# Layer-norm statistics buffer: record width, initial fill and ordering of the fill on the Vector engine

A Trainium2 kernel in raw Bass, reviewed for correctness before it was run.

## The reference

~~~python
import numpy as np
import jax
import jax.numpy as jnp
def _softmax(x, axis=-1):
    return jax.nn.softmax(x, axis=axis)
def _gelu(x):
    return jax.nn.gelu(x, approximate=True)
def _silu(x):
    return jax.nn.silu(x)
def _sigmoid(x):
    return jax.nn.sigmoid(x)
def _layernorm(x, axis=-1, eps=1e-05):
    m = jnp.mean(x, axis=axis, keepdims=True)
    v = jnp.var(x, axis=axis, keepdims=True)
    return (x - m) / jnp.sqrt(v + eps)
def _scatter_add(tgt, idx, src, axis=0):
    return tgt.at[idx].add(src)
def _segment_sum(src, seg, n):
    return jax.ops.segment_sum(src, seg, n)
kernel_name = 'mk_sandwich_d1_jaxref_r8_b83e02'
def setup_inputs(seed: int=0):
    np.random.seed(seed)
    _w = jnp.asarray
    def _L0_attn_setup():
        import jax, jax.numpy as jnp
        import numpy as np
        DIM = 128
        HEADS = 1
        HDIM = DIM // HEADS
        INNER = 16
        B, L = (2, 512)
        ROPE_BASE = 32.0
        def _apply_rope(x, pos, base):
            d = x.shape[-1]
            inv_freq = base ** (-jnp.arange(0, d, 2, dtype=jnp.float32) / d)
            ang = pos[:, None].astype(jnp.float32) * inv_freq
            emb = jnp.concatenate([ang, ang], axis=-1)
            cos = jnp.cos(emb)[None, :, None, :].astype(x.dtype)
            sin = jnp.sin(emb)[None, :, None, :].astype(x.dtype)
            x1, x2 = (x[..., :d // 2], x[..., d // 2:])
            rot = jnp.concatenate([-x2, x1], axis=-1)
            return x * cos + rot * sin
        key = jax.random.key(seed)
        ks = jax.random.split(key, 7)
        hidden_states = jax.random.normal(ks[0], (B, L, DIM), dtype=jnp.float32)
        Wq = jax.random.normal(ks[1], (DIM, DIM), dtype=jnp.float32) * 0.02
        Wk = jax.random.normal(ks[2], (DIM, DIM), dtype=jnp.float32) * 0.02
        fc1_w = jax.random.normal(ks[3], (INNER, 1), dtype=jnp.float32) * 0.1
        fc1_b = jax.random.normal(ks[4], (INNER,), dtype=jnp.float32) * 0.1
        fc2_w = jax.random.normal(ks[5], (DIM, INNER), dtype=jnp.float32) * 0.1
        fc2_b = jax.random.normal(ks[6], (DIM,), dtype=jnp.float32) * 0.1
        return {'hidden_states': hidden_states, 'Wq': Wq, 'Wk': Wk, 'fc1_w': fc1_w, 'fc1_b': fc1_b, 'fc2_w': fc2_w, 'fc2_b': fc2_b}
    _L0_attn_in = _L0_attn_setup()
    def _L0_ffn_setup():
        import jax, jax.numpy as jnp
        import numpy as np
        B, S, D, O, H, E, K = (4, 128, 128, 128, 256, 16, 4)
        key = jax.random.key(seed)
        ks = jax.random.split(key, 8)
        x = jax.random.normal(ks[0], (B, S, D), dtype=jnp.float32)
        w_gate = jax.random.normal(ks[1], (D, E), dtype=jnp.float32) * 0.01
        w_noise = jnp.zeros((D, E), dtype=jnp.float32)
        W1 = jax.random.normal(ks[2], (E, D, H), dtype=jnp.float32) * (1.0 / np.sqrt(D))
        b1 = jnp.zeros((E, H), dtype=jnp.float32)
        W2 = jax.random.normal(ks[3], (E, H, O), dtype=jnp.float32) * (1.0 / np.sqrt(H))
        b2 = jnp.zeros((E, O), dtype=jnp.float32)
        return {'x': x, 'w_gate': w_gate, 'w_noise': w_noise, 'W1': W1, 'b1': b1, 'W2': W2, 'b2': b2}
    _L0_ffn_in = _L0_ffn_setup()
    _d = {'L0_attn_hidden_states': _L0_attn_in['hidden_states'], 'L0_attn_Wq': _L0_attn_in['Wq'], 'L0_attn_Wk': _L0_attn_in['Wk'], 'L0_attn_fc1_w': _L0_attn_in['fc1_w'], 'L0_attn_fc1_b': _L0_attn_in['fc1_b'], 'L0_attn_fc2_w': _L0_attn_in['fc2_w'], 'L0_attn_fc2_b': _L0_attn_in['fc2_b'], 'L0_ffn_w_gate': _L0_ffn_in['w_gate'], 'L0_ffn_w_noise': _L0_ffn_in['w_noise'], 'L0_ffn_W1': _L0_ffn_in['W1'], 'L0_ffn_b1': _L0_ffn_in['b1'], 'L0_ffn_W2': _L0_ffn_in['W2'], 'L0_ffn_b2': _L0_ffn_in['b2']}
    _x0 = _d['L0_attn_hidden_states']
    _d['L0_attn_hidden_states'] = jax.random.normal(jax.random.fold_in(jax.random.key(seed), 1), (2, 2048, 128), dtype=_x0.dtype)
    del _x0
    return _d
def reference(L0_attn_hidden_states, L0_attn_Wq, L0_attn_Wk, L0_attn_fc1_w, L0_attn_fc1_b, L0_attn_fc2_w, L0_attn_fc2_b, L0_ffn_w_gate, L0_ffn_w_noise, L0_ffn_W1, L0_ffn_b1, L0_ffn_W2, L0_ffn_b2):
    def _L0_attn_ref(hidden_states, Wq, Wk, fc1_w, fc1_b, fc2_w, fc2_b):
        import jax, jax.numpy as jnp
        import numpy as np
        DIM = 128
        HEADS = 1
        HDIM = DIM // HEADS
        INNER = 16
        B, L = (2, 512)
        ROPE_BASE = 32.0
        def _apply_rope(x, pos, base):
            d = x.shape[-1]
            inv_freq = base ** (-jnp.arange(0, d, 2, dtype=jnp.float32) / d)
            ang = pos[:, None].astype(jnp.float32) * inv_freq
            emb = jnp.concatenate([ang, ang], axis=-1)
            cos = jnp.cos(emb)[None, :, None, :].astype(x.dtype)
            sin = jnp.sin(emb)[None, :, None, :].astype(x.dtype)
            x1, x2 = (x[..., :d // 2], x[..., d // 2:])
            rot = jnp.concatenate([-x2, x1], axis=-1)
            return x * cos + rot * sin
        b, l, _ = hidden_states.shape
        q = (hidden_states @ Wq.T).reshape(b, l, HEADS, HDIM).astype(jnp.bfloat16)
        k = (hidden_states @ Wk.T).reshape(b, l, HEADS, HDIM).astype(jnp.bfloat16)
        pos = jnp.arange(l)
        q = _apply_rope(q, pos, ROPE_BASE)
        k = _apply_rope(k, pos, ROPE_BASE)
        scores = jnp.einsum('bqhd,bkhd->bhqk', q.astype(jnp.float32), k.astype(jnp.float32)) / HDIM ** 0.5
        causal = jnp.tril(jnp.ones((l, l), dtype=bool))
        exp_qk = jnp.where(causal[None, None], jnp.exp(scores), 0.0)
        o = jnp.swapaxes(exp_qk.sum(axis=-1), 1, 2)
        o = jax.nn.relu(o @ fc1_w.T + fc1_b)
        return o @ fc2_w.T + fc2_b
    def _L0_ffn_ref(x, w_gate, w_noise, W1, b1, W2, b2):
        import jax, jax.numpy as jnp
        import numpy as np
        B, S, D, O, H, E, K = (4, 128, 128, 128, 256, 16, 4)
        logits = jnp.zeros((x.shape[0], x.shape[1], E), dtype=x.dtype).at[..., 1].set(100.0)
        top_vals, top_idx = jax.lax.top_k(logits, K)
        gates_k = jax.nn.softmax(top_vals, axis=-1)
        gates = jnp.einsum('bske,bsk->bse', jax.nn.one_hot(top_idx, E, dtype=x.dtype), gates_k)
        h = jax.nn.relu(jnp.einsum('bsd,edh->ebsh', x, W1) + b1[:, None, None, :])
        y = jnp.einsum('ebsh,eho->ebso', h, W2) + b2[:, None, None, :]
        out = jnp.einsum('ebso,bse->bso', y, gates)
        return out
    x = L0_attn_hidden_states
    x = x + _layernorm(_L0_attn_ref(_layernorm(x, axis=-1), L0_attn_Wq, L0_attn_Wk, L0_attn_fc1_w, L0_attn_fc1_b, L0_attn_fc2_w, L0_attn_fc2_b), axis=-1)
    x = x + _layernorm(_L0_ffn_ref(_layernorm(x, axis=-1), L0_ffn_w_gate, L0_ffn_w_noise, L0_ffn_W1, L0_ffn_b1, L0_ffn_W2, L0_ffn_b2), axis=-1)
    return x
_drawn_inputs = setup_inputs
def setup_inputs(seed=0):
    import zlib
    import numpy as np
    out = dict(_drawn_inputs(seed))
    spreads = {'L0_ffn_w_noise': (0.0, 0.1), 'L0_ffn_b1': (0.0, 0.1), 'L0_ffn_b2': (0.0, 0.1)}
    factors = {}
    for name, (base, spread) in spreads.items():
        noise = np.random.default_rng([zlib.crc32(name.encode()), seed]).standard_normal(out[name].shape)
        drawn = base * np.exp(spread * noise) if base else spread * noise
        out[name] = jnp.asarray(drawn.astype(out[name].dtype))
    for name, factor in factors.items():
        out[name] = (out[name] * factor).astype(out[name].dtype)
    return out
~~~

## The kernel before

This version failed with a data race:

~~~text
RaceCondition: Single-core race (core 0)
WRITE(stats) without proper synchronization with prior op WRITE(stats) which is DVE instruction #5, but this WRITE is only synchronized with DVE instructions through #0.
Prior Instruction I-569 : DVE Memset out=[dt.float32@stats_set:[[1536, 128], [1, 1536]]] mode=Const constant=0 
Current Instruction I-570 : DVE Memset out=[dt.float32@stats_set+8:[[1536, 128], [12, 128]]] mode=Const constant=984073644 
~~~

~~~python
import concourse.bass as bass
from concourse import mybir
from contextlib import ExitStack
F32 = mybir.dt.float32
BF16 = mybir.dt.bfloat16
ALU = mybir.AluOpType
ACT = mybir.ActivationFunctionType
P = 128
TILES = 4
GROUP = TILES * P
HALF = P // 2
INNER = 16
ROWS = INNER + 1
BLOCK = 32
HIDDEN = 256
HC = HIDDEN // P
EXPERT = 1
EPS = 1e-5
MASKED = -1e30
SEGMENT = 1024
PER_SEG = SEGMENT // GROUP
FRONTS = [(0, 0, 2), (0, 2, 2), (1, 0, 4), (4, 0, 4), (5, 0, 4), (2, 0, 4), (6, 0, 4), (3, 0, 4), (7, 0, 4)]
BACKS = [(0, 0, 4), (1, 0, 4), (4, 0, 4), (5, 0, 4), (2, 0, 4), (6, 0, 4), (3, 0, 4), (7, 0, 2), (7, 2, 2)]
SCALED_COLS = ()
SCALED_QK = ()
PE_SWAP = ()
HALVED = (0,)
STEPS = """
mask.0 repeat.0 load_x.6 load_x.4 load_wqk.0 load_x.3 stat1.6 var1.6 load_x.5 stat1.4 eps1.6.P rstd1.6 blank.7 wqk.0
load_x.1 var1.4 +wqk.0.A eps1.4.D load_x.8 stat1.3 norm1.6.A rstd1.4 var1.3 load_x.2 norm1.4.D blank.7 tr1.6 stat1.1
eps1.3.P tr1.4 load_table.2 rstd1.3 +tr1.6.A stat1.5 +tr1.4.A blank.1 q.6 stat1.8 load_table.3 norm1.3.P var1.5 k.6
stat1.2 +q.6.A load_table.1 k.4 eps1.5.D +k.6.A var1.8 rstd1.5 var1.2 load_fc.0 eps1.8.D var1.1 swap.6 cos.6.D q.4
+k.4.A load_b1.0 load_x.7 eps1.2.P norm1.5.A rstd1.8 tr1.3 +q.4.D load_table.0.0 fc.0 swap.4 cos.4.D +tr1.3.A tr1.5
load_table.0.1 fcmean.0 norm1.8.P k.3 load_w1.0 +tr1.5.A stat1.7 +fc.0 load_w2.0 rstd1.2 q.3 sin.6.D load_x.0 +k.3.A
load_b2.0 eps1.1.P var1.7 rope.6.D +q.3.A blank.2 tr1.8 eps1.7.D swap.3 rstd1.1 w1.0 w2mean.0 cos.3.D scores.5.0.1
scores.5.1.1 +tr1.8.A q.5 rstd1.7 +w1.0.D stat1.0 exp.5.0.1 w2.0 norm1.1.D q.8 var1.0 norm1.7.P +q.5.D b2mean.0
exp.5.1.1 scores.5.3.1 +q.8.A tr1.1 eps1.0.D sin.3.D scores.5.2.1 exp.5.3.1 tr1.7 rstd1.0 +tr1.1.D exp.5.2.1 rope.3.D
blank.1 q.1 +tr1.7.A sin.4.D b2.0 scores.2.0.0 scores.2.2.0 q.7 exp.2.0.0 norm1.0.P +q.1.D exp.2.2.0 rope.4.D
scores.2.1.0 k.1 +q.7.D b2split.0 exp.2.1.0 scores.2.3.0 +k.1.A scores.3.0.0 exp.2.3.0 swap.1 k.8 cos.1.D exp.3.0.0
sum.2 b2rows.0 scores.5.2.0 +k.8.D tr1.0 scores.3.3.0 exp.5.2.0 +tr1.0.D swap.8 hT.2 cos.8.D k.0 +hT.2 norm1.2.D
scores.5.3.0 exp.3.3.0 q.0 sin.1.D +k.0.D fc2.2 rope.1.P exp.5.3.0 +q.0.D swap.0 scores.5.1.0 part3.2 stat3.2.D k.7
cos.0.P exp.5.1.0 scores.5.0.0 +k.7.D tr1.2 eps3.2.P exp.5.0.0 sin.8.D scores.3.1.0 swap.7 k.5 +tr1.2.D rstd3.2
exp.3.1.0 sum.5 scores.3.2.0 sin.0.D +k.5.A k.2 rope.8.D exp.3.2.0 swap.5 cos.7.D hT.5 scores.7.0.1 +k.2.A rope.0.D
scores.7.1.1 sin.7.D exp.7.0.1 q.2 sum.3 +hT.5 cos.5.P x1.2 exp.7.1.1 scores.0.0.0 hT.3 fc2.5 +q.2.D exp.0.0.0 +hT.3
scores.0.1.0 stat4.2 scores.8.3.0 swap.2 exp.0.1.0 fc2.3 rope.7.P part3.5 stat3.5.D exp.8.3.0 scores.8.2.0 var4.2
exp.8.2.0 scores.8.2.1 part3.3 stat3.3.D eps4.2.P exp.8.2.1 rstd4.2 scores.7.1.0 sin.5.D exp.7.1.0 eps3.3.D sin.2.D
scores.8.3.1 norm4.2.D exp.8.3.1 scores.0.2.0 eps3.5.D rstd3.3 cos.2.D trz.2 exp.0.2.0 rope.5.D scores.0.3.0
scores.7.0.0 sum.8 exp.0.3.0 +trz.2.D rstd3.5 hT.8 exp.7.0.0 x1.3 scores.6.1.1 rope.2.P h1.2 +hT.8 x1.5 exp.6.1.1
scores.4.2.1 h0.2 stat4.3 exp.4.2.1 scores.4.0.1 fc2.8 +h1.2.A sum.7 +h0.2.D exp.4.0.1 scores.4.1.0 stat3.8.A hT.7
var4.3 scores.4.2.0 exp.4.1.0 sum.0 eps4.3.D y.2 stat4.5 rstd4.3 exp.4.2.0 eps3.8.D var4.5 rstd3.8 norm4.3.D +hT.7
eps4.5.D hT.0 x1.8 scores.1.0.0 rstd4.5 +hT.0 scores.1.1.0 part5.2 stat5.2.D exp.1.0.0 trz.3 fc2.0 norm4.5.P exp.1.1.0
stat4.8 scores.1.3.0 +trz.3.A var4.8 eps5.2.D part3.0 stat3.0.D eps4.8.P scores.6.0.1 rstd5.2 exp.1.3.0 trz.5 h1.3
+trz.5.D rstd4.8 exp.6.0.1 scores.1.2.0 out.2 eps3.0.P +h1.3.A h0.3 rstd3.0 exp.1.2.0 norm4.8.D scores.4.1.1 store.2
fc2.7 x1.0 exp.4.1.1 trz.8 +h0.3.A scores.6.2.0 scores.6.3.0 sum.1 +trz.8.A part3.7 stat3.7.D exp.6.2.0 y.3 stat4.0
eps3.7.P rstd3.7 exp.6.3.0 var4.0 x1.7 eps4.0.P hT.1 rstd4.0 h0.8 part5.3 stat5.3.D +hT.1 scores.6.2.1 +h0.8.A
scores.6.0.0 norm4.0.P exp.6.2.1 fc2.1 stat4.7 var4.7 exp.6.0.0 eps5.3.P h1.8 eps4.7.D part3.1 stat3.1.D rstd5.3 trz.0
scores.6.1.0 +h1.8.A +trz.0.A rstd4.7 scores.6.3.1 out.3 exp.6.1.0 h0.5 eps3.1.D norm4.7.D h1.0 store.3 exp.6.3.1
rstd3.1 +h0.5.D y.8 +h1.0.A sum.6 x1.1 hT.6 scores.4.3.1 +hT.6 trz.7 scores.4.3.0 part5.8 stat5.8.D exp.4.3.1 h0.0
exp.4.3.0 stat4.1 eps5.8.P rstd5.8 fc2.6 var4.1 +trz.7.A +h0.0.A out.8 eps4.1.P scores.4.0.0 rstd4.1 part3.6 stat3.6.D
h1.7 store.8 exp.4.0.0 y.0 +h1.7.A eps3.6.P sum.4 norm4.1.A rstd3.6 hT.4 h1.5 x1.6 +hT.4 stat5.0.A trz.1 stat4.6 fc2.4
+h1.5.A eps5.0.P rstd5.0 +trz.1.A var4.6 h0.7 stat3.4.A eps4.6.D h1.1 rstd4.6 out.0 +h0.7.A +h1.1.A eps3.4.P norm4.6.D
h0.1 store.0 rstd3.4 trz.6 +h0.1.D y.7 +trz.6.A x1.4 h0.6 stat5.7.A stat4.4 y.1 eps5.7.P +h0.6.A rstd5.7 var4.4
eps4.4.P out.7 rstd4.4 store.7 y.5 stat5.1.A norm4.4.D eps5.1.D rstd5.1 trz.4 part5.5 stat5.5.D h1.6 +trz.4.A out.1
h0.4 +h1.6.A eps5.5.P rstd5.5 h1.4 +h0.4.D store.1 out.5 y.6 +h1.4.A store.5 y.4 stat5.6.A eps5.6.D rstd5.6 stat5.4.A
out.6 eps5.4.P rstd5.4 store.6 out.4 store.4
"""
LETTER = {"A": "act", "D": "dve", "P": "pool"}
FRONT_STEPS = {"spread", "pswap", "stat1", "var1", "eps1", "rstd1", "norm1", "tr1", "q", "k", "cos", "sin", "rope"}
def read_steps():
    order = []
    for word in STEPS.split():
        name, *numbers = word.split(".")
        who = LETTER[numbers.pop()] if numbers[-1] in LETTER else None
        order.append((name, tuple(int(v) for v in numbers), who))
    return order
class Waits:
    def __init__(self):
        self.passed = {}
    def until(self, engine, sem, count):
        if self.passed.get((engine, sem), 0) < count:
            engine.wait_ge(sem, count)
            self.passed[engine, sem] = count
WAITS = Waits()
class Signal:
    def __init__(self, ctx, nc, name, order, owner):
        self.sems, self.place, counts = {}, {}, {}
        for step, unit, who in order:
            if step == name:
                who = who or owner
                counts[who] = counts.get(who, 0) + 1
                self.place[unit] = (who, counts[who])
        for who in counts:
            self.sems[who] = ctx.enter_context(nc.semaphore(f"{name}_{who}"))
    def done(self, instruction, *unit):
        instruction.then_inc(self.sems[self.place[unit][0]], 1)
    def wait(self, engine, *unit):
        who, count = self.place[unit]
        WAITS.until(engine, self.sems[who], count)
    def wait_all(self, engine, units):
        last = {}
        for unit in units:
            who, count = self.place[unit]
            last[who] = max(last.get(who, 0), count)
        for who, count in last.items():
            WAITS.until(engine, self.sems[who], count)
class Banks:
    def __init__(self, tensors, users, emptied):
        self.tensors, self.users, self.emptied = tensors, users, emptied
    def of(self, name, *unit):
        return self.tensors[self.users.index((name, unit)) % len(self.tensors)]
    def free(self, engine, name, *unit):
        before = self.users.index((name, unit)) - len(self.tensors)
        if before >= 0:
            who, n = self.users[before]
            for signal in self.emptied(who, *n):
                signal.wait(engine, *n)
def segments(gb):
    return -(-(gb + 1) // PER_SEG)
def build(nc, x, tables, wqk_t, fc1_wb, fc2_wb, w1, b1, w2, b2, out):
    batch, length, dim = x.shape
    n_groups = batch * length // GROUP
    per_batch = length // GROUP
    order = read_steps()
    WAITS.passed.clear()
    scale_qk = 1.0 / float(dim) ** 0.5
    x_v = x.rearrange("b (g j p) d -> (b g) p j d", j=TILES, p=P)
    out_v = out.rearrange("b (g j p) d -> (b g) p j d", j=TILES, p=P)
    with ExitStack() as ctx:
        def sb(name, shape, dt):
            return ctx.enter_context(nc.sbuf_tensor(name, shape, dt))
        def sem(name):
            return ctx.enter_context(nc.semaphore("s_" + name))
        ident = sb("ident", [P, P], F32)
        center = sb("center", [P, P], F32)
        repeat = sb("repeat", [P, P], F32)
        ident_b = sb("ident_b", [P, P], BF16)
        later = sb("later", [P, P], BF16)
        shift = sb("shift", [P, P], BF16)
        ones_b = sb("ones_b", [P, P], BF16)
        blank = sb("blank", [P, GROUP], BF16)
        half_neg = sb("half_neg", [P, TILES], F32)
        table = sb("table", [P, 2, length], BF16)
        wqk_f = sb("wqk_f", [P, 2, P], F32)
        wqk = sb("wqk", [P, 2, P], F32)
        w1_f = sb("w1_f", [P, HIDDEN], F32)
        w1_c = sb("w1_c", [P, HIDDEN], F32)
        w2_f = sb("w2_f", [P, HC, P], F32)
        w2_c = sb("w2_c", [P, HC, P], F32)
        fc_f = sb("fc_f", [ROWS, 2 + P], F32)
        fc1 = sb("fc1", [P, 2], F32)
        fc2 = sb("fc2", [P, TILES, P], F32)
        b1_s = sb("b1_s", [P, HC], F32)
        b2_f = sb("b2_f", [P, P], F32)
        b2_r = sb("b2_r", [P, 3, P], F32)
        b2_h = sb("b2_h", [P, 2, P], BF16)
        b2_s = sb("b2_s", [P, P], BF16)
        means = sb("means", [P, 4], F32)
        spare = sb("spare", [P, HC, P], F32)
        x_s = sb("x_s", [P, n_groups, TILES, P], F32)
        rows_n = sb("rows_n", [P, n_groups, TILES, P], F32)
        cols_n = sb("cols_n", [P, n_groups, GROUP], F32)
        qk = sb("qk", [P, n_groups, 2, GROUP], BF16)
        qk_swap = sb("qk_swap", [P, n_groups, 2, GROUP], BF16)
        qk_r = sb("qk_r", [P, n_groups, 2, GROUP], BF16)
        x1 = sb("x1", [P, n_groups, TILES, P], F32)
        hid = sb("hid", [P, n_groups, HC, GROUP], F32)
        sums = sb("sums", [P, n_groups, 2, TILES], F32)
        osum = sb("osum", [P, n_groups, TILES, BLOCK], F32)
        h1T = sb("h1T", [P, len(BACKS), P], F32)
        stats = sb("stats", [P, n_groups, 4, TILES, 12], F32)
        mv = sb("mv", [P, n_groups, 4, TILES, 2], F32)
        ve = sb("ve", [P, n_groups, 4, TILES], F32)
        rstd = sb("rstd", [P, n_groups, 4, TILES], F32)
        score = [ctx.enter_context(nc.psum_tensor(f"score{i}", [P, SEGMENT], F32)) for i in range(2)]
        ring = [ctx.enter_context(nc.psum_tensor(f"ring{i}", [P, GROUP], F32)) for i in range(2)]
        net = [ctx.enter_context(nc.psum_tensor(f"net{i}", [P, TILES, P], F32)) for i in range(2)]
        l_x = [sem(f"x{n}") for n in range(len(FRONTS))]
        l_table = [sem(f"table{c}") for c in range(per_batch)]
        l_half = [sem(f"half{c}") for c in range(per_batch)]
        l_swap = [sem(f"swapped{n}") for n in range(len(FRONTS))]
        l_wqk, l_fc, l_w1, l_b1, l_w2, l_b2, l_out = (sem(n) for n in ["wqk", "fc", "w1", "b1", "w2", "b2", "out"])
        s_blank, s_ident, s_center, s_mask, s_repeat = (sem(n) for n in ["blank", "ident", "center", "mask", "repeat"])
        s_shift = sem("shift")
        s_zero_b2, s_zero_fc, s_split = sem("zero_b2"), sem("zero_fc"), sem("split")
        def signal(name, owner):
            return Signal(ctx, nc, name, order, owner)
        made = {n: signal(n, "pe") for n in ["tr1", "q", "k", "scores", "hT", "fc2", "trz", "h0", "h1", "y",
                                             "wqk", "w1", "fc", "spread", "pswap"]}
        taken = {n: signal("+" + n, "act") for n in ["tr1", "q", "k", "hT", "trz", "h0", "h1", "wqk", "w1", "fc"]}
        parts = {k: signal(f"stat{k}", "dve") for k in (1, 3, 4, 5)}
        var = {1: signal("var1", "dve"), 3: parts[3], 4: signal("var4", "dve"), 5: parts[5]}
        stat_part = {k: signal(f"part{k}", "dve") for k in (3, 5)}
        eps = {k: signal(f"eps{k}", "dve") for k in (1, 3, 4, 5)}
        ready = {k: signal(f"rstd{k}", "pool") for k in (1, 3, 4, 5)}
        normed = {k: signal(f"norm{k}", "dve") for k in (1, 4)}
        cosine, sine, roped = signal("cos", "dve"), signal("sin", "dve"), signal("rope", "dve")
        exps, summed = signal("exp", "act"), signal("sum", "dve")
        x1_done, out_done = signal("x1", "dve"), signal("out", "dve")
        mean_fc, mean_w2, w2_done = signal("fcmean", "act"), signal("w2mean", "act"), signal("w2", "act")
        mean_b2, b2_mid, b2_split, b2_done = (signal(n, w) for n, w in [("b2mean", "act"), ("b2", "act"),
                                                                       ("b2split", "pool"), ("b2rows", "dve")])
        slot = {1: 0, 3: 1, 4: 2, 5: 3}
        on_pe = [(name, unit) for name, unit, who in order]
        rings = Banks(ring, [u for u in on_pe if u[0] in ("tr1", "q", "k", "pswap", "hT", "trz", "h0", "h1")],
                      lambda name, n: [sine if name == "pswap" else taken[name]])
        def net_emptied(name, n):
            if name == "spread":
                return [taken["tr1"]] if n in SCALED_COLS else [taken["q"], taken["k"]]
            return [{"fc2": x1_done, "y": out_done}.get(name) or taken[name]]
        nets = Banks(net, [u for u in on_pe if u[0] in ("fc2", "y", "wqk", "w1", "fc", "spread")], net_emptied)
        scores = Banks(score, [u for u in on_pe if u[0] == "scores"], lambda name, *unit: [exps])
        front_of = {(g, j): n for n, (g, j0, tiles) in enumerate(FRONTS) for j in range(j0, j0 + tiles)}
        def unit_of(name, n):
            g, j0, tiles = (FRONTS if name in FRONT_STEPS else BACKS)[n]
            return g, j0, tiles, slice(j0, j0 + tiles), slice(j0 * P, (j0 + tiles) * P)
        def keys_of(g, j, s):
            gb = g % per_batch
            return [(c, GROUP if c < gb else (j + 1) * P) for c in range(s * PER_SEG, min(gb + 1, (s + 1) * PER_SEG))]
        block = ctx.enter_context(nc.Block())
        @block.sync
        def _(eng):
            for name, (n, *rest), who in order:
                if name == "load_x":
                    g, j0, tiles = FRONTS[n]
                    eng.dma_start(x_s[:, g, j0:j0 + tiles], x_v[g][:, j0:j0 + tiles]).then_inc(l_x[n], 16)
                elif name == "load_table":
                    c, done = slice(n * GROUP, (n + 1) * GROUP), l_table[n]
                    if rest:
                        c, done = slice(n * GROUP + rest[0] * 2 * P, n * GROUP + (rest[0] + 1) * 2 * P), [l_half, l_table][rest[0]][n]
                    eng.dma_start(table[:, :, c], tables[:, :, c]).then_inc(done, 16)
                elif name == "load_wqk":
                    eng.dma_start(wqk_f[:, :, :], wqk_t).then_inc(l_wqk, 16)
                elif name == "load_fc":
                    eng.dma_start(fc_f[:, 2:2 + P], fc2_wb).then_inc(l_fc, 16)
                    eng.dma_start(fc_f[:, 0:2], fc1_wb).then_inc(l_fc, 16)
                elif name == "load_w1":
                    eng.dma_start(w1_f[:, :], w1[EXPERT]).then_inc(l_w1, 16)
                elif name == "load_b1":
                    eng.dma_start(b1_s[:, :], b1[EXPERT]).then_inc(l_b1, 16)
                elif name == "load_w2":
                    eng.dma_start(w2_f[:, :, :], w2[EXPERT].rearrange("(c p) o -> p c o", p=P)).then_inc(l_w2, 16)
                elif name == "load_b2":
                    eng.wait_ge(s_zero_b2, 1)
                    eng.dma_start(b2_f[0:3 * BLOCK:BLOCK, :],
                                  b2[EXPERT:EXPERT + 1, :].to_broadcast([3, P])).then_inc(l_b2, 16)
                elif name == "swap":
                    g, j0, tiles = FRONTS[n]
                    c = slice(j0 * P, (j0 + tiles) * P)
                    taken["q"].wait(eng, n)
                    taken["k"].wait(eng, n)
                    eng.dma_start(qk_swap[0:HALF, g, :, c], qk[HALF:P, g, :, c]).then_inc(l_swap[n], 16)
                    eng.dma_start(qk_swap[HALF:P, g, :, c], qk[0:HALF, g, :, c]).then_inc(l_swap[n], 16)
                elif name == "store":
                    g, j0, tiles = BACKS[n]
                    out_done.wait(eng, n)
                    eng.dma_start(out_v[g][:, j0:j0 + tiles], x_s[:, g, j0:j0 + tiles]).then_inc(l_out, 16)
            eng.wait_ge(l_out, 16 * len(BACKS))
        def wait_table(eng, n):
            g, j0, tiles = FRONTS[n]
            c = g % per_batch
            if c in HALVED and j0 < 2:
                WAITS.until(eng, l_half[c], 16)
            if c not in HALVED or j0 + tiles > 2:
                WAITS.until(eng, l_table[c], 16)
        def add_eps(eng, k, n):
            g, j0, tiles, t, _ = unit_of(f"eps{k}", n)
            var[k].wait(eng, n)
            eps[k].done(eng.tensor_scalar(ve[:, g, slot[k], t], mv[:, g, slot[k], t, 1], EPS, None, ALU.add), n)
        def norm(eng, who, k, n):
            g, j0, tiles, t, _ = unit_of(f"norm{k}", n)
            ready[k].wait(eng, n)
            if who == "act":
                for j in range(j0, j0 + tiles):
                    ins = eng.activation(rows_n[:, g, j, :], (x_s if k == 1 else x1)[:, g, j, :], ACT.Copy,
                                         scale=rstd[:, g, slot[k], j:j + 1])
                normed[k].done(ins, n)
                return
            scale = rstd[:, g, slot[k], t].unsqueeze(2).to_broadcast([P, tiles, P])
            normed[k].done(eng.tensor_tensor(rows_n[:, g, t, :], (x_s if k == 1 else x1)[:, g, t, :], scale,
                                             ALU.mult), n)
        def rope_product(eng, n, dst, src, kind, by_half):
            g, j0, tiles, _, c = unit_of("cos", n)
            t0 = (g % per_batch) * GROUP + j0 * P
            w = tiles * P
            if by_half:
                for i in range(2):
                    last = eng.tensor_tensor(dst[:, g, i, c], src[:, g, i, c], table[:, kind, t0:t0 + w], ALU.mult)
                return last
            factor = table[:, kind, t0:t0 + w].unsqueeze(1).to_broadcast([P, 2, w])
            return eng.tensor_tensor(dst[:, g, :, c], src[:, g, :, c], factor, ALU.mult)
        def cos_product(eng, n, by_half):
            wait_table(eng, n)
            taken["q"].wait(eng, n)
            taken["k"].wait(eng, n)
            cosine.done(rope_product(eng, n, qk_r, qk, 0, by_half), n)
        def rope_sum(eng, n, by_half):
            g, j0, tiles, _, c = unit_of("rope", n)
            cosine.wait(eng, n)
            sine.wait(eng, n)
            if by_half:
                for i in range(2):
                    last = eng.tensor_tensor(qk_r[:, g, i, c], qk_r[:, g, i, c], qk_swap[:, g, i, c], ALU.add)
            else:
                last = eng.tensor_tensor(qk_r[:, g, :, c], qk_r[:, g, :, c], qk_swap[:, g, :, c], ALU.add)
            roped.done(last, n)
        def shared_by_pool_and_dve(eng, who, name, n):
            if name[0:3] == "eps":
                add_eps(eng, int(name[3]), n)
            elif name in ("norm1", "norm4"):
                norm(eng, who, int(name[4]), n)
            elif name == "cos":
                cos_product(eng, n, who == "pool")
            elif name == "rope":
                rope_sum(eng, n, who == "pool")
        @block.gpsimd
        def _(eng):
            eng.memset(ident[:, :], 0.0).then_inc(s_ident, 1)
            eng.memset(center[:, :], -1.0 / P).then_inc(s_center, 1)
            eng.wait_ge(s_ident, 1)
            eng.affine_select(out=ident[:, :], in_=ident[:, :], compare_op=ALU.not_equal, fill=1.0, base=0,
                              pattern=[[-1, P]], channel_multiplier=1).then_inc(s_ident, 1)
            eng.wait_ge(s_center, 1)
            eng.affine_select(out=center[:, :], in_=center[:, :], compare_op=ALU.not_equal, fill=1.0 - 1.0 / P,
                              base=0, pattern=[[-1, P]], channel_multiplier=1).then_inc(s_center, 1)
            eng.memset(half_neg[:, :], -0.5).then_inc(s_repeat, 1)
            def make_mask():
                eng.memset(ident_b[:, :], 0.0)
                eng.memset(later[:, :], 0.0).then_inc(s_mask, 1)
                eng.wait_ge(s_mask, 1)
                eng.affine_select(out=ident_b[:, :], in_=ident_b[:, :], compare_op=ALU.not_equal, fill=1.0, base=0,
                                  pattern=[[-1, P]], channel_multiplier=1)
                eng.affine_select(out=later[:, :], in_=later[:, :], compare_op=ALU.is_ge, fill=MASKED, base=0,
                                  pattern=[[-1, P]], channel_multiplier=1).then_inc(s_mask, 1)
            def make_repeat():
                WAITS.until(eng, s_ident, 2)
                eng.tensor_copy(repeat[:, :].rearrange("p (j c) -> p j c", c=BLOCK),
                                ident[:, 0:BLOCK].unsqueeze(1).to_broadcast([P, TILES, BLOCK])).then_inc(s_repeat, 1)
            def split_b2():
                b2_mid.wait(eng, 0)
                eng.tensor_copy(b2_h[:, 0, :], b2_r[:, 0, :]).then_inc(s_split, 1)
                eng.wait_ge(s_split, 1)
                eng.tensor_tensor(b2_r[:, 1, :], b2_r[:, 0, :], b2_h[:, 0, :], ALU.subtract).then_inc(s_split, 1)
                eng.wait_ge(s_split, 2)
                eng.tensor_copy(b2_h[:, 1, :], b2_r[:, 1, :]).then_inc(s_split, 1)
                eng.wait_ge(s_split, 3)
                b2_split.done(eng.tensor_tensor(b2_r[:, 2, :], b2_r[:, 1, :], b2_h[:, 1, :], ALU.subtract), 0)
            for name, (n, *rest), who in order:
                if name == "mask":
                    make_mask()
                elif name == "shift":
                    WAITS.until(eng, s_mask, 2)
                    for a, b in ((0, HALF), (HALF, 0)):
                        eng.tensor_copy(shift[:, a:a + HALF], ident_b[:, b:b + HALF]).then_inc(s_shift, 1)
                elif name == "repeat":
                    make_repeat()
                elif name == "b2split":
                    split_b2()
                elif name[0:4] == "rstd":
                    k = int(name[4])
                    g, j0, tiles, t, _ = unit_of(name, n)
                    if n == 0 and k == 1:
                        eng.wait_ge(s_repeat, 1)
                    eps[k].wait(eng, n)
                    ready[k].done(eng.tensor_tensor(rstd[:, g, slot[k], t], ve[:, g, slot[k], t],
                                                    half_neg[:, 0:tiles], ALU.pow), n)
                elif who == "pool":
                    shared_by_pool_and_dve(eng, who, name, n)
        def take(eng, who, name, n):
            made[name].wait(eng, n)
            on_act = who == "act"
            def copy(dst, src):
                return eng.activation(dst, src, ACT.Copy) if on_act else eng.tensor_copy(dst, src)
            if name == "wqk":
                ins = copy(wqk[:, :, :], nets.of(name, n)[:, 0:2, :])
            elif name == "w1":
                ins = copy(w1_c[:, :].rearrange("p (c o) -> p c o", o=P), nets.of(name, n)[:, 0:2, :])
            else:
                src = rings.of(name, n)
                g, j0, tiles, _, c = unit_of(name, n)
                w = tiles * P
                scaled = (name == "tr1" and n in SCALED_COLS) or (name in ("q", "k") and n in SCALED_QK)
                if scaled:
                    made["spread"].wait(eng, n)
                    factor = nets.of("spread", n)[:, 0:tiles, :].rearrange("p j t -> p (j t)")
                if name in ("tr1", "trz"):
                    dst = cols_n[:, g, c]
                    ins = eng.tensor_tensor(dst, src[:, 0:w], factor, ALU.mult) if scaled else copy(dst, src[:, 0:w])
                elif name in ("q", "k"):
                    dst = qk[:, g, 0 if name == "q" else 1, c]
                    ins = eng.tensor_tensor(dst, src[:, 0:w], factor, ALU.mult) if scaled else copy(dst, src[:, 0:w])
                elif name == "hT":
                    taken["fc"].wait(eng, 0)
                    r = tiles * BLOCK
                    ins = eng.activation(h1T[0:r, n, :], src[0:r, 0:P], ACT.Relu, scale=fc1[0:r, 0:1],
                                         bias=fc1[0:r, 1:2])
                else:
                    h = int(name[1])
                    WAITS.until(eng, l_b1, 16)
                    if on_act:
                        ins = eng.activation(hid[:, g, h, c], src[:, 0:w], ACT.Relu, bias=b1_s[:, h:h + 1])
                    else:
                        ins = eng.tensor_scalar(hid[:, g, h, c], src[:, 0:w], b1_s[:, h:h + 1], 0.0, ALU.add, ALU.max)
            taken[name].done(ins, n)
        def net_source(k, n):
            name = "fc2" if k == 3 else "y"
            return made[name], nets.of(name, n)
        @block.scalar
        def _(eng):
            eng.preload_act_table_set("exp_and_others")
            for name, (n, *rest), who in order:
                if name == "exp":
                    j, s = rest
                    g = BACKS[n][0]
                    bank = scores.of("scores", n, j, s)
                    width = sum(w for _, w in keys_of(g, j, s))
                    made["scores"].wait(eng, n, j, s)
                    exps.done(eng.activation(bank[:, 0:width], bank[:, 0:width], ACT.Exp, scale=scale_qk,
                                             accum_out=sums[:, g, s, j:j + 1]), n, j, s)
                elif name == "fcmean":
                    made["fc"].wait(eng, 0)
                    bank = nets.of("fc", 0)
                    eng.activation(fc1[:, :], bank[:, 0, 0:2], ACT.Copy)
                    mean_fc.done(eng.activation(spare[:, 0, :], bank[:, 1, :], ACT.Copy, scale=-1.0 / P,
                                                accum_out=means[:, 2:3]), 0)
                elif name == "+fc":
                    mean_fc.wait(eng, 0)
                    eng.wait_ge(s_zero_fc, 1)
                    for j in range(TILES):
                        r = slice(BLOCK * j, BLOCK * (j + 1))
                        ins = eng.activation(fc2[r, j, :], nets.of("fc", 0)[r, 1, :], ACT.Identity, bias=means[r, 2:3])
                    taken["fc"].done(ins, 0)
                elif name == "w2mean":
                    eng.wait_ge(l_w2, 16)
                    for h in range(HC):
                        ins = eng.activation(spare[:, h, :], w2_f[:, h, :], ACT.Copy, scale=-1.0 / P,
                                             accum_out=means[:, h:h + 1])
                    mean_w2.done(ins, 0)
                elif name == "w2":
                    mean_w2.wait(eng, 0)
                    for h in range(HC):
                        ins = eng.activation(w2_c[:, h, :], w2_f[:, h, :], ACT.Identity, bias=means[:, h:h + 1])
                    w2_done.done(ins, 0)
                elif name == "b2mean":
                    eng.wait_ge(l_b2, 16)
                    mean_b2.done(eng.activation(spare[:, 0, :], b2_f[:, :], ACT.Copy, scale=-1.0 / P,
                                                accum_out=means[:, 3:4]), 0)
                elif name == "b2":
                    mean_b2.wait(eng, 0)
                    b2_mid.done(eng.activation(b2_r[:, 0, :], b2_f[:, :], ACT.Identity, bias=means[:, 3:4]), 0)
                elif name[0] == "+" and who != "dve":
                    take(eng, "act", name[1:], n)
                elif name in ("norm1", "norm4") and who == "act":
                    norm(eng, who, int(name[4]), n)
                elif name in ("stat3", "stat5") and who == "act":
                    k = int(name[4])
                    g, j0, tiles, t, _ = unit_of(name, n)
                    source, bank = net_source(k, n)
                    source.wait(eng, n)
                    for j in range(tiles):
                        ins = eng.activation(rows_n[:, g, j0 + j, :], bank[:, j, :], ACT.Square, scale=scale_qk,
                                             accum_out=mv[:, g, slot[k], j0 + j, 1:2])
                    var[k].done(ins, n)
        @block.vector
        def _(eng):
            eng.memset(blank[:, :], 0.0).then_inc(s_blank, 1)
            eng.memset(b2_f[:, :], 0.0).then_inc(s_zero_b2, 1)
            eng.memset(b2_s[:, :], 0.0).then_inc(s_zero_b2, 1)
            eng.memset(ones_b[:, :], 1.0)
            eng.memset(stats[:, :, :, :, :], 0.0)
            eng.memset(stats[:, :, :, :, 8], EPS * P)
            eng.memset(fc2[:, :, :], 0.0).then_inc(s_zero_fc, 1)
            for name, (n, *rest), who in order:
                if name in ("stat1", "stat4"):
                    k = int(name[4])
                    g, j0, tiles, t, _ = unit_of(name, n)
                    if k == 1:
                        eng.wait_ge(l_x[n], 16)
                    else:
                        x1_done.wait(eng, n)
                    for j in range(j0, j0 + tiles):
                        ins = eng.bn_stats(stats[:, g, slot[k], j, 0:6], (x_s if k == 1 else x1)[:, g, j, :])
                    parts[k].done(ins, n)
                elif name in ("var1", "var4"):
                    k = int(name[3])
                    g, j0, tiles, t, _ = unit_of(name, n)
                    parts[k].wait(eng, n)
                    for j in range(j0, j0 + tiles):
                        ins = eng.bn_aggr(mv[:, g, slot[k], j, :], stats[:, g, slot[k], j, :])
                    var[k].done(ins, n)
                elif name in ("part3", "part5"):
                    k = int(name[4])
                    g, j0, tiles, t, _ = unit_of(name, n)
                    source, bank = net_source(k, n)
                    source.wait(eng, n)
                    for j in range(tiles):
                        ins = eng.bn_stats(stats[:, g, slot[k], j0 + j, 0:6], bank[:, j, :])
                    stat_part[k].done(ins, n)
                elif name in ("stat3", "stat5") and who == "dve":
                    k = int(name[4])
                    g, j0, tiles, t, _ = unit_of(name, n)
                    stat_part[k].wait(eng, n)
                    for j in range(j0, j0 + tiles):
                        ins = eng.bn_aggr(mv[:, g, slot[k], j, :], stats[:, g, slot[k], j, :])
                    var[k].done(ins, n)
                elif name == "sin":
                    wait_table(eng, n)
                    if n in PE_SWAP:
                        g, j0, tiles, t, c = unit_of(name, n)
                        w, t0 = tiles * P, (g % per_batch) * GROUP + j0 * P
                        made["pswap"].wait(eng, n)
                        factor = table[:, 1, t0:t0 + w].unsqueeze(1).to_broadcast([P, 2, w])
                        halves = rings.of("pswap", n)[:, 0:2 * w].rearrange("p (i t) -> p i t", i=2)
                        sine.done(eng.tensor_tensor(qk_swap[:, g, :, c], halves, factor, ALU.mult), n)
                    else:
                        eng.wait_ge(l_swap[n], 32)
                        sine.done(rope_product(eng, n, qk_swap, qk_swap, 1, False), n)
                elif name == "sum":
                    g, j0, tiles, t, _ = unit_of(name, n)
                    segs = range(segments(g % per_batch))
                    exps.wait_all(eng, [(n, j, s) for j in range(j0, j0 + tiles) for s in segs])
                    row = [sums[:, g, s, t].unsqueeze(2).to_broadcast([P, tiles, BLOCK]) for s in segs]
                    if len(row) == 2:
                        ins = eng.tensor_tensor(osum[:, g, t, :], row[0], row[1], ALU.add)
                    else:
                        ins = eng.tensor_copy(osum[:, g, t, :], row[0])
                    summed.done(ins, n)
                elif name in ("x1", "out"):
                    k = 3 if name == "x1" else 5
                    g, j0, tiles, t, _ = unit_of(name, n)
                    dst, prev = (x1, x_s) if k == 3 else (x_s, x1)
                    _, bank = net_source(k, n)
                    ready[k].wait(eng, n)
                    for j in range(tiles):
                        ins = eng.scalar_tensor_tensor(dst[:, g, j0 + j, :], bank[:, j, :],
                                                       rstd[:, g, slot[k], j0 + j:j0 + j + 1], prev[:, g, j0 + j, :],
                                                       ALU.mult, ALU.add)
                    (x1_done if k == 3 else out_done).done(ins, n)
                elif name == "b2rows":
                    b2_split.wait(eng, 0)
                    eng.wait_ge(s_zero_b2, 2)
                    for i in range(3):
                        r = slice(BLOCK * i, BLOCK * i + 1)
                        ins = eng.tensor_copy(b2_s[r, :], b2_r[r, i, :])
                    b2_done.done(ins, 0)
                elif name[0] == "+" and who == "dve":
                    take(eng, "dve", name[1:], n)
                elif who == "dve" and name[0:4] in ("eps1", "eps3", "eps4", "eps5", "norm", "cos", "rope"):
                    shared_by_pool_and_dve(eng, "dve", name, n)
        @block.tensor
        def _(eng):
            eng.wait_ge(s_blank, 1)
            for name, (n, *rest), who in order:
                if name == "blank":
                    for _ in range(n):
                        eng.matmul(score[1][:, GROUP:SEGMENT], blank[:, 0:P], blank[:, :], start=True, stop=True)
                elif name == "wqk" or name == "w1":
                    nets.free(eng, name, n)
                    eng.wait_ge(s_center, 2)
                    eng.wait_ge(l_wqk if name == "wqk" else l_w1, 16)
                    weight = wqk_f[:, :, :] if name == "wqk" else w1_f[:, :]
                    made[name].done(eng.matmul(nets.of(name, n)[:, 0:2, :], center[:, :], weight, start=True, stop=True), n)
                elif name == "fc":
                    nets.free(eng, name, n)
                    eng.wait_ge(s_repeat, 2)
                    eng.wait_ge(l_fc, 32)
                    bank = nets.of(name, n)
                    eng.matmul(bank[:, 0, 0:2], repeat[0:ROWS, :], fc_f[:, 0:2], start=True, stop=True)
                    made[name].done(eng.matmul(bank[:, 1, :], repeat[0:ROWS, :], fc_f[:, 2:2 + P], start=True,
                                               stop=True), n)
                elif name in ("tr1", "trz"):
                    g, j0, tiles, t, _ = unit_of(name, n)
                    rings.free(eng, name, n)
                    WAITS.until(eng, s_ident, 2)
                    src = rows_n
                    if name == "tr1" and (n in SCALED_COLS or n in SCALED_QK):
                        src = x_s
                        WAITS.until(eng, l_x[n], 16)
                    else:
                        normed[1 if name == "tr1" else 4].wait(eng, n)
                    bank = rings.of(name, n)
                    for j in range(tiles):
                        mm = eng.transpose(bank[:, j * P:(j + 1) * P], src[:, g, j0 + j, :], ident[:, :])
                    made[name].done(mm, n)
                elif name == "spread":
                    g, j0, tiles, t, _ = unit_of(name, n)
                    nets.free(eng, name, n)
                    WAITS.until(eng, s_ident, 2)
                    ready[1].wait(eng, n)
                    bank = nets.of(name, n)
                    for j in range(tiles):
                        mm = eng.transpose(bank[:, j, :], rstd[:, g, 0, j0 + j:j0 + j + 1].to_broadcast([P, P]), ident[:, :])
                    made[name].done(mm, n)
                elif name == "pswap":
                    g, j0, tiles, t, c = unit_of(name, n)
                    rings.free(eng, name, n)
                    WAITS.until(eng, s_shift, 2)
                    taken["q"].wait(eng, n)
                    taken["k"].wait(eng, n)
                    w = tiles * P
                    for i in range(2):
                        mm = eng.matmul(rings.of(name, n)[:, i * w:(i + 1) * w], shift[:, :], qk[:, g, i, c],
                                        start=True, stop=True)
                    made[name].done(mm, n)
                elif name in ("q", "k", "h0", "h1"):
                    g, j0, tiles, t, c = unit_of(name, n)
                    rings.free(eng, name, n)
                    taken["tr1" if name in "qk" else "trz"].wait(eng, n)
                    taken["wqk" if name in "qk" else "w1"].wait(eng, 0)
                    weight = wqk[:, "qk".index(name), :] if name in "qk" else w1_c[:, int(name[1]) * P:(int(name[1]) + 1) * P]
                    made[name].done(eng.matmul(rings.of(name, n)[:, 0:tiles * P], weight, cols_n[:, g, c],
                                               start=True, stop=True), n)
                elif name == "scores":
                    j, s = rest
                    g = BACKS[n][0]
                    gb, g0 = g % per_batch, g - g % per_batch
                    keys = keys_of(g, j, s)
                    scores.free(eng, name, n, j, s)
                    roped.wait_all(eng, [(front_of[g, j],)] + [(front_of[g0 + c, i],) for c, w in keys
                                                               for i in range(w // P)])
                    bank = scores.of(name, n, j, s)
                    query = qk_r[:, g, 0, j * P:(j + 1) * P]
                    at = 0
                    for c, width in keys:
                        mm = eng.matmul(bank[:, at:at + width], query, qk_r[:, g0 + c, 1, 0:width],
                                        start=True, stop=c < gb)
                        at += width
                    if c == gb:
                        WAITS.until(eng, s_mask, 2)
                        mm = eng.matmul(bank[:, at - P:at], ident_b[:, :], later[:, :], start=False, stop=True)
                    made[name].done(mm, n, j, s)
                elif name == "hT":
                    g, j0, tiles, t, _ = unit_of(name, n)
                    rings.free(eng, name, n)
                    summed.wait(eng, n)
                    made[name].done(eng.transpose(rings.of(name, n)[0:tiles * BLOCK, 0:P],
                                                  osum[:, g, t, :].rearrange("p j c -> p (j c)"), ident[:, :]), n)
                elif name == "fc2":
                    g, j0, tiles, t, _ = unit_of(name, n)
                    nets.free(eng, name, n)
                    taken["hT"].wait(eng, n)
                    r = tiles * BLOCK
                    made[name].done(eng.matmul(nets.of(name, n)[:, 0:tiles, :], h1T[0:r, n, :], fc2[0:r, 0:tiles, :],
                                               start=True, stop=True), n)
                elif name == "y":
                    g, j0, tiles, t, _ = unit_of(name, n)
                    nets.free(eng, name, n)
                    b2_done.wait(eng, 0)
                    w2_done.wait(eng, 0)
                    bank = nets.of(name, n)
                    eng.matmul(bank[:, 0:tiles, :], ones_b[:, :], b2_s[:, :].unsqueeze(1).to_broadcast([P, tiles, P]),
                               start=True, stop=False)
                    taken["h0"].wait(eng, n)
                    taken["h1"].wait(eng, n)
                    for j in range(tiles):
                        for h in range(HC):
                            mm = eng.matmul(bank[:, j, :], hid[:, g, h, (j0 + j) * P:(j0 + j + 1) * P], w2_c[:, h, :],
                                            start=False, stop=(j == tiles - 1 and h == HC - 1))
                    made[name].done(mm, n)
def kernel(**inputs):
    import numpy as np
    import concourse.bacc as bacc
    from concourse.bass_utils import run_bass_kernel_spmd
    x = np.asarray(inputs["L0_attn_hidden_states"])
    _, length, dim = x.shape
    inv_freq = np.float32(32.0) ** (-np.arange(0, dim, 2, dtype=np.float32) / np.float32(dim))
    ang = np.arange(length, dtype=np.float32)[None, :] * inv_freq[:, None]
    cos, sin = np.cos(ang), np.sin(ang)
    tables = np.stack([np.concatenate([cos, cos]), np.concatenate([-sin, sin])], axis=1)
    arrays = {
        "x": x,
        "tables": tables.astype(np.dtype("bfloat16")),
        "wqk_t": np.stack([np.asarray(inputs["L0_attn_Wq"]).T, np.asarray(inputs["L0_attn_Wk"]).T], axis=1),
        "fc1_wb": np.concatenate([np.stack([np.asarray(inputs["L0_attn_fc1_w"]).reshape(-1),
                                            np.asarray(inputs["L0_attn_fc1_b"])], axis=1),
                                  np.array([[0.0, 1.0]], np.float32)]),
        "fc2_wb": np.concatenate([np.asarray(inputs["L0_attn_fc2_w"]).T,
                                  np.asarray(inputs["L0_attn_fc2_b"]).reshape(1, -1)]),
        "w1": np.asarray(inputs["L0_ffn_W1"]),
        "b1": np.ascontiguousarray(np.asarray(inputs["L0_ffn_b1"]).reshape(-1, HC, P).transpose(0, 2, 1)),
        "w2": np.asarray(inputs["L0_ffn_W2"]),
        "b2": np.asarray(inputs["L0_ffn_b2"]),
    }
    nc = bacc.Bacc("TRN2", target_bir_lowering=False, num_devices=1)
    aps = {n: nc.dram_tensor(n, a.shape, mybir.dt.from_np(a.dtype), kind="ExternalInput").ap()
           for n, a in arrays.items()}
    out = nc.dram_tensor("out", x.shape, F32, kind="ExternalOutput").ap()
    build(nc, **aps, out=out)
    r = run_bass_kernel_spmd(nc, [arrays], core_ids=[0])
    return r.results[0]["out"]
~~~

## The change

Each layer-norm statistics record holds the two triples that `bn_stats` writes, followed by one constant triple with count 0, mean 0 and summed square `EPS * P`, so that `bn_aggr` returns a variance that already carries epsilon. The record shrinks from twelve to nine floats, and only the constant triple is filled at start-up, by two memsets on disjoint columns. Both memsets increment `s_zero_b2`, and the Vector engine waits for the total of four before it continues, so every later statistics instruction is ordered after the fill.

~~~diff
--- before.py
+++ after.py
@@ -166,9 +166,9 @@
         hid = sb("hid", [P, n_groups, HC, GROUP], F32)
         sums = sb("sums", [P, n_groups, 2, TILES], F32)
         osum = sb("osum", [P, n_groups, TILES, BLOCK], F32)
         h1T = sb("h1T", [P, len(BACKS), P], F32)
-        stats = sb("stats", [P, n_groups, 4, TILES, 12], F32)
+        stats = sb("stats", [P, n_groups, 4, TILES, 9], F32)
         mv = sb("mv", [P, n_groups, 4, TILES, 2], F32)
         ve = sb("ve", [P, n_groups, 4, TILES], F32)
         rstd = sb("rstd", [P, n_groups, 4, TILES], F32)
         score = [ctx.enter_context(nc.psum_tensor(f"score{i}", [P, SEGMENT], F32)) for i in range(2)]
@@ -465,10 +465,11 @@
             eng.memset(blank[:, :], 0.0).then_inc(s_blank, 1)
             eng.memset(b2_f[:, :], 0.0).then_inc(s_zero_b2, 1)
             eng.memset(b2_s[:, :], 0.0).then_inc(s_zero_b2, 1)
             eng.memset(ones_b[:, :], 1.0)
-            eng.memset(stats[:, :, :, :, :], 0.0)
-            eng.memset(stats[:, :, :, :, 8], EPS * P)
+            eng.memset(stats[:, :, :, :, 6:8], 0.0).then_inc(s_zero_b2,1)
+            eng.memset(stats[:, :, :, :, 8], EPS * P).then_inc(s_zero_b2,1)
+            eng.wait_ge(s_zero_b2,4)
             eng.memset(fc2[:, :, :], 0.0).then_inc(s_zero_fc, 1)
             for name, (n, *rest), who in order:
                 if name in ("stat1", "stat4"):
                     k = int(name[4])
~~~

## The check

The check is the build for the chip, then a run in the instruction-level simulator with its race detector on. The run must end, and the outputs must be finite and agree with the reference within bounds. The ways it can end:

A. it passes
B. a data race: two accesses to the same memory (SBUF, PSUM or DRAM) that nothing orders, a PSUM bank conflict among them
C. a semaphore race: a wait that different increments can meet, or an increment or clear that is not ordered with a wait and can change what the wait sees
D. deadlock or hang: instructions wait on each other for ever, whether the build finds the cycle, the simulator stops, or the run times out
E. NaN or inf turns up in an output or on the way
F. wrong values: finite, but they differ from the reference by more than the check allows
G. a read of memory that was never written or still holds another tile's data, or an access out of bounds
H. the build refuses the kernel: no space, an operand or instruction that the hardware rules do not allow, or a check of the builder such as low-precision accumulation
I. the chip stops the program with an error

## The review, before the run

**The reported race.** The old pair wrote column 8 twice: a memset of the whole record, then `stats[..., 8]`. The new pair writes columns 6:8 and column 8. With row step 9 these are offsets 9r+6, 9r+7 and 9r+8, which never coincide. The two memsets are not ordered with each other, but they share no element. Only their address ranges interleave. The unchanged `table[:, :, c]` loads interleave the same way with nothing between them, so an exact overlap test is already assumed by the design.

**Fill against later readers.** `bn_aggr` reads `stats[:, g, slot[k], j, :]`, all nine columns. Columns 0:6 come from `bn_stats`, ordered by `parts[k].wait` or `stat_part[k].wait`. Columns 6:9 come from the memsets, ordered by `eng.wait_ge(s_zero_b2,4)`. The Trainium skill's Vector engine page says queue order alone does not make a same-engine read after write safe, so this wait is needed, and it is present.

**Counts on `s_zero_b2`.** The increments are b2_f 1, b2_s 2, stats 6:8 3 and stats 8 4, all from the Vector engine in queue order. SP waits for 1 before `load_b2`, which the b2_f memset meets. `b2rows` waits for 2. The new wait for 4 needs only instructions already issued ahead of it, so it cannot block. No other engine increments this semaphore, so no foreign increment can meet a wait.

**Uninitialised reads.** Dropping the full memset leaves 0:6 unwritten until `bn_stats`. Every `stat3.*.D` has its part step (2, 5, 3, 0, 7, 1, 6), and so does every `stat5.*.D` (2, 3, 8, 5). The `.A` units (stat3: 8, 4; stat5: 0, 7, 1, 6, 4) write `mv[..., 1:2]` directly and never call `bn_aggr`. `eps` reads only `mv[..., 1]`.

**Shapes and space.** There are 8·4·4 = 128 records per partition, so 1152 floats, or 4608 bytes, less than before. The fill is a regular pattern of 128 rows by 2. PSUM use is unchanged at 8 + 4 + 4 KiB, exactly 16 KiB.

**Other ordering looked at.**
- `ones_b` carries no increment, but `y` waits for `b2_done`, a later Vector instruction.
- `half_neg` is read by `rstd1.6` before the explicit `s_repeat` wait at n == 0. The wait on `s_mask` in `make_mask` follows that memset in the Pool queue and covers it.
- The late `blank.1` after `exp.5.2.1` writes columns 512:1024 of `score[1]`. That exp touches 384 columns, so it uses the other bank.
- `fc2` is filled after the new wait and still signals `s_zero_fc`.

**Numerics.** The extra triple has count 0, so the total stays 128, the mean is unchanged and the variance gains 1.28e-3/128 = 1e-5. `add_eps` still adds `EPS`, so the `bn_aggr` paths carry 2e-5 while the Square paths carry 1e-5. Layer norms 1 and 4 have variance near 1 or above. For norm 3 the smallest case is the first query row, where the sum is about 1 and the output variance about 0.01. The scale there is off by roughly 5e-4, and later rows are far less affected. The feed-forward variance is of order 0.5. This is an inconsistency, but small beside the bf16 rounding of q and k.

**Least trusted place.** This is `bn_aggr` on nine floats, an odd number of triples with a zero count in the last. A builder that demands multiples of six would refuse it. A model that divides each summed square by its own count would give inf or NaN. If the instruction pools triples by total count, both concerns vanish. The earlier run built with twelve floats but stopped before any `bn_aggr` executed.

Chances: A 77%, B 6%, C 2%, D 1%, E 2%, F 4%, G 1%, H 6%, I 1%.

Forecast: A

## The result

The version passed the check.

## Why

**The reported pair.** The earlier run decides this place. Its message names two writes: I-569 fills the whole record, `[[1536, 128], [1, 1536]]`, and I-570 fills column 8, `[[1536, 128], [12, 128]]`. Every column-8 element was written twice with no wait between.

The new fills are `stats[:, :, :, :, 6:8]` and `stats[:, :, :, :, 8]`. With nine floats per record they touch offsets 9r+6, 9r+7 and 9r+8, so they share no element. No wait stands between them, because `eng.wait_ge(s_zero_b2,4)` comes after both. Disjointness therefore removed this report, not the semaphore. The pass also shows that the detector accepts two unordered writes whose address ranges only interleave. Writing `6:9` in the first fill would have restored the same overlap (not run).

**Columns 0:6.** The whole-record memset also overlapped the later `bn_stats` writes to `0:6`. With those columns left out of the fill, each has one kind of writer. The price is that nothing initialises them, so each `bn_aggr` must follow its own `bn_stats`. `parts[k].wait(eng, n)` and `stat_part[k].wait(eng, n)` do this. Every `stat3` or `stat5` step marked `D` has its `part3` or `part5` step. The `A` steps write `mv[..., 1:2]` through Square and never read the record. A `D` unit without its part step would fail, because `stat_part` would have no place for it (not run).

**Columns 6:9 into `bn_aggr`.** Two things order them. The wait for 4 stands ahead of all steps. In addition, each `bn_aggr` stands behind a wait for an increment from a `bn_stats` that comes later in the same queue than the fills. The detector's wording, "synchronized with DVE instructions through #0", suggests that such a wait covers everything earlier in the queue. The wait for 4 may therefore be redundant; a version without it was not run.

**Counts on `s_zero_b2`.** The four increments come from the Vector engine in queue order: `b2_f`, `b2_s`, then the two fills. SP's wait for 1 can be met only once `b2_f` is cleared, and the wait for 2 in `b2rows` once `b2_s` is cleared. If a new increment stood ahead of the `b2_f` memset, `load_b2` could start on a buffer still being cleared. If one `.then_inc` were missing, the total would stop at 3 and the Vector engine would hang at its own wait. Neither was run.

**Nine-float record.** The build accepted it, and the outputs were finite and in bounds, so the zero-count third triple caused no refusal, inf or NaN. If the triple is read as count, mean and summed square, it adds `EPS * P`/128 = 1e-5 to the variance. `add_eps` then adds `EPS` again, so `bn_aggr` paths would carry 2e-5 and Square paths 1e-5.

**What stays open.** The pass shows the result is within tolerance. It does not show the exact role of column 8, because an error of this size may hide inside the bounds. Width, filled columns and wait changed together, so no run isolates the width or the wait.

## On a chip

No chip run is shown, and the Vector engine page cited below does not describe `bn_aggr`, so its handling of a nine-float record with a zero count is settled for the simulator only. The Vector engine page of the Trainium skill reports that same-engine reads without a semaphore can be stale on silicon; by the code, the waits before each `bn_aggr` cover that for `stats`.

## The review in hindsight

The forecast was right. The deciding step was comparing offsets: "offsets 9r+6, 9r+7 and 9r+8, which never coincide". Together with the earlier tool message, this accounts for the disappearance of the reported race. Listing every `D` step against its part step closed the uninitialised read that dropping the full fill could have opened.

One claim is stronger than the code supports. Of `eng.wait_ge(s_zero_b2,4)` the review says "this wait is needed". Each `bn_aggr` already stands behind a wait on an increment from a Vector instruction later than the fills, and the review accepts that kind of ordering for `ones_b`, where `b2_done` is "a later Vector instruction". By the same reasoning the new wait may be redundant.

The 6% given to a refused build was a fair reserve, since nothing shown before the run settled whether nine floats would be accepted. The possible doubled epsilon was found and sized, and the pass is consistent with its being harmless at these tolerances.

## What to carry to other kernels

When two fills of one SBUF buffer by one engine race, check first whether they need to overlap at all; giving each element one writer removed the report here without a wait between the fills, though the readers still need theirs. This does not carry over to two engines in PSUM: the Trainium skill's PSUM page reports that they collide on one bank and 32-partition quadrant even at disjoint columns. After shrinking a fill, list every reader of the columns it no longer covers and find the write and the wait that precede each read. When a semaphore gains increments, recount every existing wait on it and check which engines or DMAs increment it; where one engine's queue makes all the increments, keep those that lower thresholds rely on first in that queue.
